# A change to a kernel

A Trainium2 kernel in raw Bass. Each change is traced through the code before it is run; then its result is given, and at the end why.

## The inputs

From the reference program:

~~~python
kernel_name = 'mk_gnn_preln_d4_gnn_r32_c58b31'
~~~

The reference program's inputs, by name, type and shape:

~~~text
x: float32 [50000, 128]
src: int32 [25000]
dst: int32 [25000]
edge_type_9: int32 [25000]
L0_gnn_W_msg: float32 [128, 128]
L0_gnn_b_msg: float32 [128]
L0_gnn_edge_embed: float32 [9, 128]
L0_gnn_W_ih: float32 [384, 128]
L0_gnn_W_hh: float32 [384, 128]
L0_gnn_b_ih: float32 [384]
L0_gnn_b_hh: float32 [384]
L1_gnn_W: float32 [128, 128]
L1_gnn_virtual_node: float32 [1, 128]
L2_gnn_coeffs_t: float32 [3]
L2_gnn_lin_weight: float32 [3, 128, 128]
L2_gnn_lin_bias: float32 [3, 128]
L2_gnn_att_src: float32 [3, 1, 4, 32]
L2_gnn_att_dst: float32 [3, 1, 4, 32]
L3_gnn_W1_l: float32 [128, 128]
L3_gnn_b1: float32 [128]
L3_gnn_W1_r: float32 [128, 128]
L3_gnn_W2_l: float32 [128, 128]
L3_gnn_b2: float32 [128]
L3_gnn_W2_r: float32 [128, 128]
~~~

## The kernel

This version passes the check below. Parts that the changes do not touch are left out, as marked.

~~~python
import concourse.bass as bass
from concourse import mybir
from concourse.alu_op_type import AluOpType as ALU
from contextlib import ExitStack
F32 = mybir.dt.float32
I32 = mybir.dt.int32
BF16 = mybir.dt.bfloat16
F16 = mybir.dt.float16
U8 = mybir.dt.uint8
ACT = mybir.ActivationFunctionType
AX_X = mybir.AxisListType.X
P = 128
D = 128
NODES = 50000
EDGES = 25000
GROUP = 4
W = GROUP * D
GROUPS = -(-NODES // W)
TILES = GROUPS * GROUP
NODES_PAD = TILES * P
COLS = -(-EDGES // P)
EDGES_PAD = COLS * P
# ... lines 23 to 28 stand in the diff
TYPE_STEPS = 7
HEADS = 4
HD = D // HEADS
XT_W = D + HEADS
SUMS = COLS * XT_W
# ... lines 34 to 37 left out
class Ctx:
    def __init__(self, nc, stack):
        self.nc, self.stack = nc, stack
    def sb(self, name, shape, dt=F32):
        return self.stack.enter_context(self.nc.sbuf_tensor(name, shape, dt))
    def ps(self, name, shape, dt=F32):
        return self.stack.enter_context(self.nc.psum_tensor(name, shape, dt))
def stepper(eng, sem, count):
    def step(ins):
        count[0] += 1
        ins.then_inc(sem, 1)
        eng.wait_ge(sem, count[0])
    return step
def rows(table, q, width=D):
    return table[q * W:(q + 1) * W, :].rearrange("(p j) d -> p (j d)", p=P)
def tile(t, j):
    return t[:, j * D:(j + 1) * D]
# ... lines 55 to 61 stand in the diff
    n_rows = values.shape[0]
    r, b, f, o = (c[k][0:n_rows, 0:width] for k in ("rest", "part_b", "part_f", "chosen"))
    step(v.tensor_copy(r, values))
    for n in range(SPLIT):
# ... lines 66 to 73 left out
def first_edges(nc, A, K):
    S = K["sem"]
    with ExitStack() as st:
# ... lines 77 to 81 left out
        tri = c.sb("tri", [P, P]); tri_x = c.sb("tri_x", [P, P]); top = c.sb("top_row", [P, P]); full = c.sb("full", [P, P])
        run = c.sb("tile_run", [P, COLS]); base = c.sb("tile_base", [P, COLS])
        typ_i = c.sb("typ_i", [HALF, 2 * P], I32); typ_b = c.sb("typ_b", [HALF, 2 * P], BF16)
        kind = c.sb("type_of_row", [STACK, 1]); part = c.sb("part_of_row", [STACK, SPLIT])
        emb = c.sb("emb", [STACK, D]); bm = c.sb("b_msg", [STACK, D]); emb_s = c.sb("emb_split", [STACK, D], BF16)
        sp_t = {"rest": c.sb("sp_rest", [STACK, D]), "part_b": c.sb("sp_b", [STACK, D], BF16),
                "part_f": c.sb("sp_f", [STACK, D]), "chosen": c.sb("sp_o", [STACK, D])}
# ... lines 89 to 95 stand in the diff
        lo_h = c.sb("e0_low_hot", [P, 2, W], BF16); hi_h = c.sb("e0_high_sign", [P, 2, GROUP, TILES + 1], BF16)
        bs = c.sb("e0_bn", [P, 2, GROUP, 6]); mv = c.sb("e0_mv", [P, 2, GROUP, 2]); sd = c.sb("e0_sd", [P, 2, GROUP])
        rs = c.sb("e0_rs", [P, 2, GROUP]); nm = c.sb("e0_nm", [P, 2, GROUP])
        has = c.sb("has_edge", [P, TILES]); cum = c.sb("signs_summed", [P, TILES + 1]); place = c.sb("place", [P, TILES]); place_t = c.sb("place_t", [98, GROUP * P], U8)
        pT = [c.ps(f"e0_pT{b}", [P, W]) for b in range(2)]; pM = [c.ps(f"e0_pM{b}", [P, W]) for b in range(2)]
        pS = [c.ps(f"e0_pS{b}", [P, W]) for b in range(2)]; pH = c.ps("e0_hist", [P, TILES + 1])
        pX = c.ps("e0_prefix", [P, TILES])
        Z = K["sums"]
# ... lines 104 to 110 stand in the diff
                 (b_ih[:], A["b_ih"]), (b_hh[:], A["b_hh"]), (K["w_ih"][:], A["w_ih"]), (K["w_hh"][:], A["w_hh"])]
        @block.sync
        def _(sp):
            for t, src in urgent:
                sp.dma_start(t, src).then_inc(S["ids_loaded"], 16)
            for t, src in loads:
                sp.dma_start(t, src).then_inc(S["loaded"], 16)
            sp.wait_ge(S["types_clipped"], 1)
            sp.dma_start(K["types_d"].rearrange("(q n) -> q n", q=HALF), typ_b[:]).then_inc(S["types_stored"], 16)
            sp.wait_ge(S["types_stored"], 16)
            for n in range(STEPS // TYPE_STEPS):
                b = n % 2
                if n >= 2:
                    sp.wait_ge(S["type_hot"], (n - 1) * TYPE_STEPS)
                a = n * TYPE_STEPS * W
                sp.dma_start(ty[:, b, :], K["types_d"][a:a + TYPE_STEPS * W].partition_broadcast(STACK)
                             ).then_inc(S["types_in"][b], 16)
            sp.wait_ge(S["places_turned"], 1)
            sp.dma_start(K["place_d"].rearrange("(b q n) -> q b n", b=GROUP, q=98),
                         place_t[:].rearrange("q (b n) -> q b n", b=GROUP)).then_inc(S["places_stored"], 16)
            sp.wait_ge(S["places_stored"], 16)
        @block.gpsimd
        def _(pool):
            pool.memset(nought[:], 0.0).then_inc(S["e0_nought"], 1)
            pool.wait_ge(S["rows_known"], 1)
            for i in range(COLS):
                s, j = divmod(i, GROUP)
                k = s % DEEP
                if j == 0 and s >= DEEP:
                    pool.wait_ge(S["e0_normed"], (s - DEEP + 1) * GROUP)
                pool.indirect_dma_start(g[:, k * GROUP + j, :], None, A["x"],
                                        bass.IndirectOffsetOnAxis(K["src_row"][:, i:i + 1], 0),
                                        bounds_check=NODES_PAD - 1, oob_is_err=False).then_inc(S["gathered"][k], 16)
        @block.vector
        def _(v):
# ... lines 146 to 167 left out
            v.tensor_copy(K["src_row"][:], tmp[:, 0, :]).then_inc(S["rows_known"], 1)
            v.tensor_scalar(edge[:], four[:, 1, :], -1.0, -0.5, ALU.mult, ALU.add)
            step(v.tensor_scalar(K["dst_row"][:], tmp[:, 1, :], float(NODES_PAD - 1), None, ALU.min))
            step(v.tensor_copy(prv[:], prv_i[:]))
            step(v.tensor_tensor(first[:], prv[:], val[:, 1, :], ALU.is_equal))
            step(v.tensor_scalar(first[:], first[:], -1.0, 1.0, ALU.mult, ALU.add))
            v.wait_ge(S["loaded"], 16 * len(loads))
            v.tensor_tensor(first[:], first[:], K["valid"][:], ALU.mult).then_inc(S["first_known"], 1)
            step(v.tensor_scalar(typ_i[:], typ_i[:], 0.0, float(TYPES_USED - 1), ALU.max, ALU.min))
            v.tensor_copy(typ_b[:], typ_i[:]).then_inc(S["types_clipped"], 1)
# ... lines 178 to 183 stand in the diff
            step(v.tensor_copy(K["seg_row"][:], tmp[:, 0, :]))
            step(v.tensor_copy(tmp[:, 1, :], pM[0][:, 0:COLS]))
            step(v.scalar_tensor_tensor(tmp[:, 0, :], tmp[:, 1, :], 1.0, pT[1][:, 0:COLS], ALU.add, ALU.subtract))
            step(v.tensor_tensor(tmp[:, 0, :], tmp[:, 0, :], K["valid"][:], ALU.mult))
            step(v.tensor_scalar(K["seg"][:], tmp[:, 0, :], -1.0, None, ALU.add))
            step(v.tensor_copy(seg16[:], K["seg"][:]))
# ... lines 190 to 193 left out
            regs = [v.alloc_register(f"e0_seg{j}") for j in range(GROUP)]
            def add_sums(s):
                at = offsets(v, regs, K["seg_row"], s * GROUP, EDGES_PAD)
# ... lines 197 to 212 left out
            def stats(s):
                b, k = s % 2, s % DEEP
                v.wait_ge(S["gathered"][k], 64 * (s // DEEP + 1))
# ... lines 216 to 226 left out
            for s in range(STEPS + 4):
# ... lines 228 to 239 left out
                if 0 <= s - 1 < STEPS:
                    m = s - 1
                    n, r = divmod(m, TYPE_STEPS)
                    v.wait_ge(S["types_in"][n % 2], 16 * (n // 2 + 1))
# ... lines 244 to 256 left out
            step(v.tensor_copy(K["win_row"][:], place[:]))
# ... lines 258 to 263 left out
        def _(act):
            act.wait_ge(S["e0_nought"], 1)
            for s in range(STEPS):
                act.activation(Z[:, s * W:(s + 1) * W], nought[:], ACT.Identity).then_inc(S["cleared"], 1)
# ... lines 268 to 276 left out
            def turned(s):
# ... lines 278 to 280 left out
                act.activation(hT[:, s % 2, :], pT[s % 2][:], ACT.Identity).then_inc(S["e0_hT"], 1)
            def message(s):
# ... lines 283 to 285 left out
                act.activation(msg[:, s % 2, :], pM[s % 2][:], ACT.Identity).then_inc(S["e0_msg"], 1)
# ... lines 287 to 293 left out
            def deviation(s):
# ... lines 295 to 298 left out
                act.activation(sd[:, b, :], mv[:, b, :, 1], ACT.Sqrt, bias=K["eps"][:, 0:1]).then_inc(S["e0_sd"], 1)
# ... lines 300 to 309 left out
        @block.tensor
        def _(pe):
# ... lines 312 to 317 stand in the diff
                b = s % 2
                pe.wait_ge(S["e0_hT"], s + 1)
# ... lines 320 to 361 left out
            pe.matmul(pH[:, 0:TILES], tri_x[:], has[:], start=True, stop=True).then_inc(S["node_prefix"], 1)
# ... lines 363 to 366 left out
TYPES_USED = 9
def gru_nodes(nc, A, K):
    S = K["sem"]
    with ExitStack() as st:
        c = Ctx(nc, st)
        IN, WIN, WIDE = 11, 3, 4 * W
# ... lines 373 to 375 left out
        nm = c.sb("gru_nm", [P, 2, 2, GROUP]); half = c.sb("gru_minus_half", [P, 2, GROUP])
# ... lines 377 to 379 left out
        h1 = c.sb("gru_h1", [P, 3, W])
        pA, pW, pB, pR, pH, pI, pZ, pO = (c.ps(f"gru_p{k}", [P, W]) for k in "AWBRHIZO")
        Z = K["sums"]
        sx, sl, sw, so, sh = (S[n] for n in ("node_x_in", "place_in", "gru_win_in", "node_x_out", "node_h_out"))
        block = st.enter_context(nc.Block())
        Q = GROUPS
        @block.sync
        def _(sp):
            regs = [[sp.alloc_register(f"gru_win{b}{j}") for j in range(GROUP)] for b in range(2)]
            def load(q):
                if q >= 4:
                    sp.wait_ge(S["gru_mv0"], q - 3)
                if q >= IN:
                    sp.wait_ge(S["node_h"], q - IN + 1)
                    sp.wait_ge(so[(q - IN) % 3], 16 * ((q - IN) // 3 + 1))
                sp.dma_start(x[:, q % IN, :], rows(A["x"], q)).then_inc(sx[q % 4], 16)
            def load_places(n):
# ... lines 397 to 399 left out
                sp.dma_start(lr[:, n % 2, 0:wide], K["place_d"][n * WIDE:n * WIDE + wide].partition_broadcast(P)).then_inc(sl[n % 2], 16)
            def load_windows(q):
                at = offsets(sp, regs[q % 2], K["win_row"], q * GROUP, EDGES_PAD)
                if q >= WIN:
                    sp.wait_ge(S["node_win_turned"], q - WIN + 1)
                for j in range(GROUP):
                    sp.dma_start(tile(win[:, q % WIN, :], j), Z[:, bass.ds(at[j], P)]).then_inc(sw[q % WIN], 16)
            def store(q):
                sp.wait_ge(S["node_xo"], q + 1)
                if q >= 3:
                    sp.wait_ge(so[q % 3], 16 * (q // 3))
                sp.dma_start(rows(K["x1"], q), x[:, q % IN, :]).then_inc(so[q % 3], 16)
            def store_h(q):
                sp.wait_ge(S["node_h"], q + 1)
                sp.dma_start(rows(K["h1"], q), h1[:, q % 3, :]).then_inc(sh[q % 3], 16)
# ... lines 415 to 425 left out
            for k in range(3):
                sp.wait_ge(so[k], 16 * ((Q - 1 - k) // 3 + 1))
                sp.wait_ge(sh[k], 16 * ((Q - 1 - k) // 3 + 1))
        @block.gpsimd
        def _(pool):
# ... lines 431 to 451 left out
            def mix(q):
# ... lines 453 to 456 left out
                pool.tensor_tensor(hw[:, b, :], hT[:, q % 3, :], g[:, b, :], ALU.subtract).then_inc(S["gru_d"], 1)
# ... lines 458 to 683 left out
def edge_sums(nc, A, K, tag, table, side, scaled=False):
    S = K["sem"]
    at0 = K["edge_passes"] * STEPS
    K["edge_passes"] += 1
    uses = {k: K["gathers"][k] for k in range(DEEP)}
# ... lines 689 to 691 left out
    with ExitStack() as st:
# ... lines 693 to 695 left out
        g = c.sb(n("rows"), [P, DEEP * GROUP, D]); oh = c.sb(n("hot"), [P, 2, W]); nought = c.sb(n("nought"), [P, W])
# ... lines 697 to 702 left out
        Z = K["sums"]
        in_s, add_s, out_s = S["edge_node_in"], S["pair_in"], S["side_out"]
        turned_s, sT_s, prod_s, done_s = (S[f"side_{m}"] for m in ("turned", "T", "product", "done"))
        block = st.enter_context(nc.Block())
        Q = GROUPS
        N0 = K["side_passes"] * GROUPS
# ... lines 709 to 711 left out
        def _(sp):
            def load(q):
                if q >= R:
                    sp.wait_ge(turned_s, N0 + q - R + 1)
                if q >= 4:
                    sp.wait_ge(in_s[(N0 + q) % 4], 16 * ((N0 + q) // 4))
                sp.dma_start(sr[:, q % R, :], rows(s_rows, q)).then_inc(in_s[(N0 + q) % 4], 16)
                if sa is not None:
                    if q >= R:
                        sp.wait_ge(done_s, N0 + q - R + 1)
                    if q >= 4:
                        sp.wait_ge(add_s[(A0 + q) % 4], 16 * ((A0 + q) // 4))
                    sp.dma_start(sa[:, q % R, :], rows(K["x3"], q)).then_inc(add_s[(A0 + q) % 4], 16)
            def store(q):
                sp.wait_ge(done_s, N0 + q + 1)
                sp.dma_start(rows(s_out, q), so[:, (N0 + q) % 3, :]).then_inc(out_s[(N0 + q) % 3], 16)
            for q in range(Q + 5):
                if q < Q:
                    load(q)
                if q >= 5:
                    store(q - 5)
            for k in range(3):
                sp.wait_ge(out_s[k], 16 * ((N0 + Q - 1 - k) // 3 + 1))
        @block.gpsimd
        def _(pool):
            pool.memset(nought[:], 0.0).then_inc(S["nought_set"], 1)
            for i in range(COLS):
                s, j = divmod(i, GROUP)
                k = s % DEEP
                if j == 0 and s >= DEEP:
                    pool.wait_ge(S["summed"], at0 + s - DEEP + 1)
                pool.indirect_dma_start(g[:, k * GROUP + j, :], None, table,
                                        bass.IndirectOffsetOnAxis(K["src_row"][:, i:i + 1], 0),
                                        bounds_check=NODES_PAD - 1, oob_is_err=False).then_inc(S["gathered"][k], 16)
        @block.vector
        def _(v):
            regs = [v.alloc_register(n(f"seg{j}")) for j in range(GROUP)]
# ... lines 749 to 763 left out
            def add_sums(s):
                at = offsets(v, regs, K["seg_row"], s * GROUP, EDGES_PAD)
# ... lines 766 to 775 left out
            def side_add(q):
# ... lines 777 to 780 left out
                if how == "table":
                    v.wait_ge(add_s[(A0 + q) % 4], 16 * ((A0 + q) // 4 + 1))
                    v.tensor_tensor(so[:, o, :], pY[b][:], sa[:, q % R, :], ALU.add).then_inc(done_s, 1)
# ... lines 784 to 803 left out
        def _(act):
            act.wait_ge(S["nought_set"], K["side_passes"])
            def clear(s):
                act.activation(Z[:, s * W:(s + 1) * W], nought[:], ACT.Identity).then_inc(S["cleared"], 1)
            def copy_T(q):
# ... lines 809 to 811 left out
                if how != "totals":
                    act.activation(sT[:, q % 2, :], pT[q % 2][:], ACT.Identity).then_inc(sT_s, 1)
                elif q < Q - 1:
                    act.activation(sT[:, q % 2, :], pT[q % 2][:], ACT.Identity, accum_out=node_sum[:, q:q + 1]).then_inc(sT_s, 1)
# ... lines 816 to 820 left out
            def copy_out(q):
# ... lines 822 to 824 left out
                act.activation(so[:, (N0 + q) % 3, :], pY[q % 2][:], ACT.Identity).then_inc(done_s, 1)
# ... lines 826 to 837 left out
        def _(pe):
            if how == "totals":
                gat_products(pe, K)
            def sums(s):
                b, k = s % 2, s % DEEP
                pe.wait_ge(S["gathered"][k], uses[k] + 64 * (s // DEEP + 1))
# ... lines 844 to 875 left out
def gat_matrices(v, K):
    S, G = K["sem"], K["gat_in"]
    step = stepper(v, S["gat_vector"], [0])
# ... lines 879 to 890 left out
    bias = G["bias"]
# ... lines 892 to 897 left out
def gat_products(pe, K):
    S, G = K["sem"], K["gat_in"]
    pe.wait_ge(S["gat_ready"], 1)
    pe.matmul(G["pu"][:, 0:2 * HEADS], G["w2"][:], G["ab"][:, D:D + 2 * HEADS], start=True, stop=True)
    pe.matmul(G["pu"][:, 2 * HEADS:4 * HEADS + D], G["bias_bc"][:], G["ab"][:], start=True, stop=True).then_inc(S["gat_products"], 1)
def gin_nodes(nc, A, K):
    S = K["sem"]
    with ExitStack() as st:
        c = Ctx(nc, st)
        IN, QN, WIDE = 12, 8, 4 * W
        x = c.sb("gin_x", [P, IN, W]); q1 = c.sb("gin_q1", [P, QN, W]); lr = c.sb("gin_place", [P, 2, WIDE], U8)
        win = c.sb("gin_win", [P, 2, W]); zr = c.sb("gin_zr", [P, 2, W]); pl = c.sb("gin_hot", [P, 2, W])
        v3 = c.sb("gin_v3", [P, SPLIT]); vw = c.sb("gin_vw", [SPLIT, D]); vw_wide = c.sb("gin_vw_wide", [SPLIT, W], BF16)
# ... lines 911 to 917 stand in the diff
        Q, N0 = GROUPS, GROUPS
# ... lines 919 to 926 stand in the diff
                sp.dma_start(x[:, q % IN, :], rows(K["x1"], q)).then_inc(sx[(N0 + q) % 4], 16)
                if q >= QN:
                    sp.wait_ge(S["node_xo"], N0 + q - QN + 1)
                sp.dma_start(q1[:, q % QN, :], rows(K["q1"], q)).then_inc(sq[q % 4], 16)
            def load_places(n):
                if n >= 2:
                    sp.wait_ge(S["node_hot"], N0 + 4 * n - 4)
                wide = min(WIDE, NODES_PAD - n * WIDE)
# ... lines 935 to 964 stand in the diff
                if q >= 2:
                    v.wait_ge(S["node_spread"], N0 + q - 1)
                v.tensor_scalar(pl[:, q % 2, :], lr[:, n % 2, m * W:(m + 1) * W], K["row_no"][:, 0:1], None, ALU.is_equal
                                ).then_inc(S["node_hot"], 1)
            def result(q):
                t, o = q1[:, q % QN, :], x[:, q % IN, :]
                v.wait_ge(S["node_spread"], N0 + q + 1)
                v.wait_ge(sq[q % 4], 16 * (q // 4 + 1))
                v.tensor_tensor(t, t, pB[q % 2][:], ALU.add).then_inc(S["gin_sum"], 1)
                v.wait_ge(S["gin_sum"], q + 1)
                v.wait_ge(sx[(N0 + q) % 4], 16 * ((N0 + q) // 4 + 1))
# ... lines 976 to 981 stand in the diff
            split_bf16(v, step, vw_wide[:, 0:D], vw[:], K["mask3"][:], D, scratch)
# ... lines 983 to 1005 stand in the diff
                    ins = pe.matmul(tile(pW[b], j), tile(win[:, b, :], j), K["w1"][:], start=True, stop=True)
                ins.then_inc(S["node_win_turned"], 1)
            def spread(q):
                b = q % 2
                if q >= 2:
                    pe.wait_ge(S["gin_sum"], q - 1)
# ... lines 1012 to 1018 left out
            pe.wait_ge(S["gin_v3"], 1)
            pe.matmul(pV[:], v3[:], K["w1"][:], start=True, stop=True).then_inc(S["gin_vw"], 1)
            window(0)
            pe.wait_ge(S["gin_bias"], 1)
            for q in range(Q):
                if q + 1 < Q:
                    window(q + 1)
                spread(q)
def gat_rows(nc, A, K):
# ... lines 1028 to 1038 stand in the diff
        pX = [[c.ps(f"gat_pX{b}{m}", [P, 2, XT_W]) for m in range(2)] for b in range(2)]
        G = K["sums"][:].rearrange("p (i w) -> p i w", w=XT_W)
        block = st.enter_context(nc.Block())
        @block.gpsimd
        def _(pool):
            for i in range(COLS):
                s, j = divmod(i, GROUP)
# ... lines 1046 to 1062 stand in the diff
                    ins = v.bn_aggr(mv[:, b, j, :], bs[:, b, j, :])
                ins.then_inc(S["gat_mv"], 1)
            def scale(s):
                b = s % 2
                v.wait_ge(S["gat_sd"], s + 1)
                if s >= 2:
                    v.wait_ge(S["gat_normed"], s - 1)
                v.reciprocal(rs[:, b, :], sd[:, b, :]).then_inc(S["gat_rs"], 1)
                v.wait_ge(S["gat_rs"], s + 1)
                v.scalar_tensor_tensor(nm[:, b, :], mv[:, b, :, 0], -1.0, rs[:, b, :], ALU.mult, ALU.mult).then_inc(S["gat_nm"], 1)
            for s in range(STEPS):
                stats(s)
                scale(s)
        @block.scalar
        def _(act):
            def deviation(s):
                b = s % 2
                act.wait_ge(S["gat_mv"], s + 1)
                if s >= 2:
# ... lines 1082 to 1093 stand in the diff
                act.wait_ge(S["gat_turned"], s + 1)
                if s >= 2:
                    act.wait_ge(S["gat_product"], s - 1)
                for m in range(2):
                    ins = act.activation(hT[:, s % 2, m * W:(m + 1) * W], pT[s % 2][m][:], ACT.Identity)
                ins.then_inc(S["gat_hT"], 1)
# ... lines 1100 to 1114 left out
        def _(pe):
            def turn(s):
                pe.wait_ge(S["gat_normed"], s + 1)
                if s >= 2:
                    pe.wait_ge(S["gat_hT"], s - 1)
# ... lines 1120 to 1122 left out
            def product(s):
                pe.wait_ge(S["gat_hT"], s + 1)
# ... lines 1125 to 1138 left out
def gat_weights(nc, A, K):
    S = K["sem"]
    H, N, L = HEADS, HALF, 2 * P
    with ExitStack() as st:
# ... lines 1143 to 1150 left out
        G = K["sums"][:].rearrange("p (i w) -> p i w", w=XT_W)
        block = st.enter_context(nc.Block())
        turns = [0]
        @block.sync
        def _(sp):
            for n, name in enumerate(("prv_r", "dst_r", "nxt_r")):
                sp.dma_start(ids[:, n, :], A[name]).then_inc(S["gw_loaded"], 16)
# ... lines 1158 to 1228 left out
        def _(act):
            act.wait_ge(S["gw_diff"], 1)
            act.activation(ex[:, 0:H, :], A_[:], ACT.Exp).then_inc(S["gw_exp"], 1)
        @block.tensor
        def _(pe):
            ident = K["ident"]
            pe.wait_ge(S["gw_alpha"], 1)
            for h in range(H):
                for m in range(2):
                    ins = pe.transpose(pA[h // 2][:, h % 2, m * P:(m + 1) * P], al[:, h, m, :], ident[:])
            ins.then_inc(S["gw_alpha_turned"], 1)
            for turn, n in ((1, H), (2, H), (3, CHANNELS), (4, CHANNELS)):
                pe.wait_ge(S["gw_ends"], turn)
                pe.transpose(pL[0:n, 0, :], small[:, 0, 0:n], ident[0:N, 0:N])
                pe.transpose(pL[0:n, 1, :], small[:, 1, 0:n], ident[0:N, 0:N]).then_inc(S["gw_ends_turned"], 1)
                pe.wait_ge(S["gw_line"], turn)
                pe.transpose(pC[:, 0:n], line[0:n, 1, 0:N], ident[0:n, 0:n]).then_inc(S["gw_carry"], 1)
            pe.wait_ge(S["gw_weights"], 1)
            for h in range(CHANNELS):
                for m in range(2):
                    ins = pe.transpose(pO[h // 2][:, h % 2, m, :], ex[:, h, m * P:(m + 1) * P], ident[0:N, 0:N])
            ins.then_inc(S["gw_weights_turned"], 1)
def gat_sums(nc, A, K):
    S = K["sem"]
    at0 = K["edge_passes"] * STEPS
    K["edge_passes"] += 1
    with ExitStack() as st:
# ... lines 1256 to 1258 left out
        Z = K["sums"]
        G = Z[:].rearrange("p (i w) -> p i w", w=XT_W)
        block = st.enter_context(nc.Block())
        @block.gpsimd
        def _(pool):
            for s in range(STEPS):
                i = s * GROUP
                if s >= 3:
                    pool.wait_ge(S["summed"], at0 + s - 2)
                pool.tensor_tensor(wr[:, s % 3, :].rearrange("p (i h e) -> p i h e", i=GROUP, h=HEADS),
                                   G[:, i:i + GROUP, 0:D].rearrange("p i (h e) -> p i h e", h=HEADS),
                                   K["weight"][:, i:i + GROUP, :].unsqueeze(3).to_broadcast([P, GROUP, HEADS, HD]), ALU.mult
                                   ).then_inc(S["gs_weighted"], 1)
        @block.scalar
        def _(act):
            for s in range(STEPS):
                act.wait_ge(S["gs_weighted"], s + 1)
                act.activation(Z[:, s * W:(s + 1) * W], K["nought"][:], ACT.Identity).then_inc(S["cleared"], 1)
            act.wait_ge(S["gs_weighted"], STEPS)
            act.activation(Z[:, EDGES_PAD:EDGES_PAD + P], K["nought"][:, 0:P], ACT.Identity).then_inc(S["gs_end_cleared"], 1)
        @block.vector
        def _(v):
            regs = [[v.alloc_register(f"gs_seg{b}{j}") for j in range(GROUP)] for b in range(2)]
            at = {}
# ... lines 1283 to 1306 left out
        def _(pe):
            for s in range(STEPS):
                b = s % 2
                pe.wait_ge(S["gs_weighted"], s + 1)
                pe.wait_ge(S["hot"], at0 + s + 1)
                if s >= 2:
                    pe.wait_ge(S["added"], (at0 + s - 1) * GROUP)
                for j in range(GROUP):
                    ins = pe.matmul(tile(pS[b], j), tile(wr[:, s % 3, :], j), tile(oh[:, b, :], j), start=True, stop=True)
                ins.then_inc(S["summed"], 1)
def spread_nodes(nc, A, K, tag, added, out, w=None, relu=False, norm=None):
    S = K["sem"]
    with ExitStack() as st:
        c = Ctx(nc, st)
        IN, WIDE = 12, 4 * W
        n = lambda s: f"{tag}_{s}"
        x = c.sb(n("x"), [P, IN, W]); lr = c.sb(n("place"), [P, 2, WIDE], U8)
        win = c.sb(n("win"), [P, 2, W]); zr = c.sb(n("zr"), [P, 2, W]); pl = c.sb(n("hot"), [P, 2, W])
# ... lines 1325 to 1332 left out
        Z = K["sums"]
        block = st.enter_context(nc.Block())
        Q, stage = GROUPS, K["node_passes"]
        N0, L0 = stage * GROUPS, (stage - 1) * GROUPS
        K["node_passes"] += 1
        @block.sync
        def _(sp):
            def load(q):
                if q >= IN:
                    sp.wait_ge(out_s[(N0 + q - IN) % 3], 16 * ((N0 + q - IN) // 3 + 1))
                    if norm is not None:
                        sp.wait_ge(h_s, L0 + q - IN + 1)
                if q >= 4:
                    sp.wait_ge(x_s[(N0 + q) % 4], 16 * ((N0 + q) // 4))
                sp.dma_start(x[:, q % IN, :], rows(added, q)).then_inc(x_s[(N0 + q) % 4], 16)
            def load_places(m):
# ... lines 1349 to 1351 left out
                sp.dma_start(lr[:, m % 2, 0:wide], K["place_d"][m * WIDE:m * WIDE + wide].partition_broadcast(P)).then_inc(l_s[m % 2], 16)
            def store(q):
                sp.wait_ge(xo_s, N0 + q + 1)
                if q >= 3:
                    sp.wait_ge(out_s[(N0 + q) % 3], 16 * ((N0 + q) // 3))
                sp.dma_start(rows(out, q), x[:, q % IN, :]).then_inc(out_s[(N0 + q) % 3], 16)
            def store_h(q):
                sp.wait_ge(h_s, L0 + q + 1)
                sp.dma_start(rows(norm, q), hn[:, q % 3, :]).then_inc(hout_s[(L0 + q) % 3], 16)
# ... lines 1361 to 1374 left out
        def _(pool):
            regs = [pool.alloc_register(n(f"win{j}")) for j in range(GROUP)]
            for q in range(Q):
                at = offsets(pool, regs, K["win_row"], q * GROUP, EDGES_PAD)
                if q >= 2:
                    pool.wait_ge(turned_s, N0 + q - 1)
                for j in range(GROUP):
                    ins = pool.tensor_copy(tile(win[:, q % 2, :], j), Z[:, bass.ds(at[j], P)])
                ins.then_inc(win_s, 1)
        @block.vector
        def _(v):
# ... lines 1386 to 1409 left out
            def scale(q):
# ... lines 1411 to 1416 left out
                v.scalar_tensor_tensor(nm[:, b, :], mv[:, b, :, 0], -1.0, rs[:, b, :], ALU.mult, ALU.mult).then_inc(nm_s, 1)
# ... lines 1418 to 1428 left out
        def _(act):
            def window(q):
# ... lines 1431 to 1434 left out
                act.activation(zr[:, b, :], pW[b][:], ACT.Identity).then_inc(zr_s, 1)
            def deviation(q):
# ... lines 1437 to 1440 left out
                act.activation(sd[:, b, :], mv[:, b, :, 1], ACT.Sqrt, bias=K["eps"][:, 0:1]).then_inc(sd_s, 1)
# ... lines 1442 to 1450 left out
            def positive(q):
                act.wait_ge(yo_s, q + 1)
                act.activation(x[:, q % IN, :], x[:, q % IN, :], ACT.Relu).then_inc(xo_s, 1)
# ... lines 1454 to 1492 left out
e0_nought e0_signs has_known node_prefix places_known places_in_rows e0_turned e0_hT e0_msg
gru_ve gru_half gru_mv_set gru_hn_v gru_nm0 gru_h_turned gru_hn gru_n gru_d gru_z gru_e gru_turned_back gru_new gru_bn0
# ... lines 1495 to 1505 stand in the diff
        c = Ctx(nc, st)
        def newsem(name):
            return st.enter_context(nc.semaphore(name))
        S = {name: newsem(name) for name in SEMS}
        for name, count in SLOTS.items():
            S[name] = [newsem(f"{name}{k}") for k in range(count)]
        K = {"sem": S, "edge_passes": 1, "node_passes": 2, "side_passes": 0, "gathers": {k: 64 * len(range(k, STEPS, DEEP)) for k in range(DEEP)}}
# ... lines 1513 to 1519 stand in the diff
                                ("b1_bc", [P, D], F32), ("b2_wide", [SPLIT, W], BF16), ("mask3", [SPLIT, SPLIT], F32),
                                ("w1l", [P, D], F32), ("w1r", [P, D], F32), ("w2l", [P, D], F32), ("w2r", [P, D], F32),
                                ("inv_deg", [P, COLS], F32)):
# ... lines 1523 to 1528 stand in the diff
            K[name] = dram(name, [NODES_PAD, D])
        first_edges(nc, A, K)
        gru_nodes(nc, A, K)
        with ExitStack() as s1:
            c1 = Ctx(nc, s1)
            G = {"lw": c1.sb("lw", [P, 3, D]), "lwt": c1.sb("lwt", [P, 3, D]), "w2": c1.sb("w2", [P, D]), "coef": c1.sb("coef", [P, 3]),
                 "cols": c1.sb("att_cols", [P, 3, 3]), "acol": c1.sb("acol", [P, 3]), "blk": c1.sb("blk", [P, HEADS]),
                 "ab": c1.sb("ab", [P, D + 2 * HEADS]), "bias_bc": c1.sb("bias_bc", [P, P]), "bias": c1.sb("bias3", [SPLIT, XT_W]),
# ... lines 1537 to 1541 left out
            loads = [(G["lw"][:], A["lin_w"]), (G["lwt"][:], A["lin_wt"]), (G["coef"][:], A["coef"].partition_broadcast(P)),
# ... lines 1543 to 1546 left out
            K["gat_loads"] = len(loads)
            with nc.Block() as block:
                @block.sync
                def _(sp):
                    for t, src in loads:
# ... lines 1552 to 1560 stand in the diff
                @block.vector
                def _(v):
                    v.memset(K["nought"][:], 0.0)
            gat_rows(nc, A, K)
            gat_weights(nc, A, K)
            gat_sums(nc, A, K)
        spread_nodes(nc, A, K, "gn", K["x2"], K["x3"], norm=K["h3"])
        edge_sums(nc, A, K, "e3", K["h3"], (K["h3"], K["w1r"], K["p3"], "bias"), scaled=True)
        spread_nodes(nc, A, K, "s1", K["p3"], K["g1"], w=K["w1l"], relu=True)
        edge_sums(nc, A, K, "e4", K["g1"], (K["g1"], K["w2r"], K["y3"], "table"), scaled=True)
        spread_nodes(nc, A, K, "s2", K["y3"], out, w=K["w2l"])
def kernel(**inputs):
    import numpy as np
# ... lines 1574 to 1587 left out
    arrays = {
        "x": x.reshape(GROUPS, GROUP, P, D).transpose(0, 2, 1, 3).reshape(NODES_PAD, D),
        "src": by_tile(np.pad(a["src"], (0, pad_e))), "dst": by_tile(dst[1:-1]), "prv": by_tile(dst[:-2]),
        "dst_r": by_row(dst[1:-1]), "prv_r": by_row(dst[:-2]), "nxt_r": by_row(dst[2:]),
        "etype": by_row(np.pad(a["edge_type_9"], (0, pad_e))),
        "valid": by_tile((e < EDGES).astype(np.float32)),
        "ident": np.eye(P, dtype=np.float32),
# ... lines 1595 to 1600 stand in the diff
        "mask3": np.eye(SPLIT, dtype=np.float32),
        "emb": np.tile(np.pad(a["L0_gnn_edge_embed"], ((0, TYPES - TYPES_USED), (0, 0))), (SPLIT, 1)),
# ... lines 1603 to 1615 left out
    A = {k[3:]: nc.dram_tensor(k, v.shape, mybir.dt.from_np(v.dtype), kind="ExternalInput").ap()
# ... lines 1617 to 1622 left out
~~~

## The check

Each version is built for the chip and then run in the instruction-level simulator with its race detector on. The run must end, and the outputs must be finite and agree with the reference within bounds. A version can fail by a data race, a semaphore race, a deadlock, NaN or inf, wrong values, a read of memory that it has not written, or a refusal by the build. The simulator fills memory that was never written with NaN and refuses most reads of bytes that still belong to an earlier tile. The race detector takes semaphore waits and drains, with what follows from them, as order. Queue order serves between TensorE's matmuls and transposes, except in the row-tile case below; on another engine it does not order a compute instruction's write after an earlier compute instruction's read, whatever the distance. It also counts as data races, when nothing orders them, two engines on one PSUM bank and 32-partition quadrant, reads included; two matmuls from different row tiles of one tiling mode into one bank and quadrant; and two Pool instructions in which different Q7 cores both read or both write the same 16 partitions, the cores being counted from each operand's start partition. A wait on an engine's compute instruction covers its earlier compute instructions. Most reads of SBUF or PSUM bytes last written under another tensor's name are refused, padding included.

## Change 1, to the kernel above

~~~diff
--- before.py
+++ after.py
@@ -23,6 +23,8 @@
 STEPS = COLS // GROUP
 HALF = COLS // 2
 DEEP = 5
+KEPT = 20
+RING = 3
 TYPES = 16
 SPLIT = 3
 STACK = SPLIT * TYPES
@@ -55,7 +57,7 @@
 def places_in(stage, n):
     return 16 * (stage * (13 if n % 2 == 0 else 12) + n // 2 + 1)
 def offsets(eng, regs, row, first, top):
-    eng.reg_load(regs, row[0:1, first:first + GROUP])
+    eng.reg_load(regs, row[0:1, first:first + len(regs)])
     return [eng.snap(r, min_val=0, max_val=top) for r in regs]
 def split_bf16(v, step, out, values, mask, width, c):
     rest, part_b, part_f = c["rest"], c["part_b"], c["part_f"]
@@ -89,7 +91,7 @@
         w_msg = c.sb("w_msg", [D, D]); b_ih = c.sb("b_ih", [P, 3]); b_hh = c.sb("b_hh", [P, 3])
         tio = c.sb("iota_tiles", [P, TILES + 1], F16); lio = c.sb("iota_low", [P, P], F16)
         low16 = c.sb("low16", [P, COLS], F16); seg16 = c.sb("seg16", [P, COLS], F16); edge = c.sb("minus_high", [P, COLS])
-        nought = c.sb("e0_nought", [P, W])
+        nought = c.sb("e0_nought", [P, W]); end_row = c.sb("end_row", [P, P])
         g = c.sb("e0_rows", [P, DEEP * GROUP, D]); h = c.sb("e0_h", [P, 2, W]); hT = c.sb("e0_hT", [P, 2, W])
         msg = c.sb("e0_msg", [P, 2, W]); oh = c.sb("e0_hot", [P, 2, W]); ty = c.sb("e0_types", [STACK, 2, TYPE_STEPS * W], BF16)
         th = c.sb("e0_type_hot", [STACK, 2, W], BF16)
@@ -104,7 +106,7 @@
         vec = [0]
         block = st.enter_context(nc.Block())
         urgent = [(ids[:, 0, :], A["src"]), (ids[:, 1, :], A["dst"]), (prv_i[:], A["prv"])]
-        loads = [(tri[:], A["tri"]), (tri_x[:], A["tri_x"]), (top[:], A["top"]), (K["valid"][:], A["valid"]),
+        loads = [(tri[:], A["tri"]), (tri_x[:], A["tri_x"]), (top[:], A["top"]), (end_row[:], A["end"]), (K["valid"][:], A["valid"]),
                  (typ_i[:], A["etype"]), (kind[:], A["kind"]), (part[:], A["part"]), (emb[:], A["emb"]),
                  (bm[:], A["b_msg"].partition_broadcast(STACK)), (w_msg[:], A["w_msg"]), (K["ident"][:], A["ident"]),
                  (tio[:], A["iota_t"]), (lio[:], A["iota_l"]), (K["iota"][:], A["iota"]), (K["row_no"][:], A["row_no"]),
@@ -178,6 +180,8 @@
             step(v.tensor_tensor(emb[:], emb[:], bm[:], ALU.add))
             split_bf16(v, step, emb_s[:], emb[:], part[:], D, sp_t)
             v.wait_ge(S["prefix"], 1)
+            step(v.tensor_scalar(tmp[:, 0, :], pM[1][:, 0:COLS], float(GROUPS - 1), 1.0, ALU.min, ALU.add))
+            step(v.tensor_copy(K["groups_needed"][:], tmp[:, 0, :]))
             step(v.tensor_tensor_scan(run[:], one[:, 0:COLS], pT[0][:, 0:COLS], 0.0, ALU.mult, ALU.add))
             step(v.tensor_tensor(base[:], run[:], pT[0][:, 0:COLS], ALU.subtract))
             step(v.scalar_tensor_tensor(tmp[:, 0, :], pT[1][:, 0:COLS], -1.0, base[:], ALU.add, ALU.add))
@@ -312,6 +316,7 @@
             pe.wait_ge(S["first_known"], 1)
             pe.matmul(pT[0][:, 0:COLS], full[:], first[:], start=True, stop=True)
             pe.matmul(pT[1][:, 0:COLS], top[:], first[:], start=True, stop=True)
+            pe.matmul(pM[1][:, 0:COLS], end_row[:], quo[:, 1, :], start=True, stop=True)
             pe.matmul(pM[0][:, 0:COLS], tri[:], first[:], start=True, stop=True).then_inc(S["prefix"], 1)
             pe.wait_ge(S["e0_ready"], 1)
             def messages(s):
@@ -911,7 +916,7 @@
         scratch = {"rest": c.sb("g_rest", [SPLIT, D]), "part_b": c.sb("g_b", [SPLIT, D], BF16),
                    "part_f": c.sb("g_f", [SPLIT, D]), "chosen": c.sb("g_o", [SPLIT, D])}
         pW = [c.ps(f"gin_pW{b}", [P, W]) for b in range(2)]; pB = [c.ps(f"gin_pB{b}", [P, W]) for b in range(2)]
-        pV = c.ps("gin_pV", [SPLIT, D])
+        pV = c.ps("gin_pV", [SPLIT, D]); ring = c.sb("gin_dst_rows", [P, RING, W])
         Z = K["sums"]
         sx, sq, sl, so = (S[m] for m in ("node_x_in", "pair_in", "place_in", "node_x_out"))
         block = st.enter_context(nc.Block())
@@ -919,8 +924,6 @@
         @block.sync
         def _(sp):
             def load(q):
-                if q >= IN:
-                    sp.wait_ge(so[(N0 + q - IN) % 3], 16 * ((N0 + q - IN) // 3 + 1))
                 if q >= 4:
                     sp.wait_ge(sx[(N0 + q) % 4], 16 * ((N0 + q) // 4))
                     sp.wait_ge(sq[q % 4], 16 * (q // 4))
@@ -935,30 +938,53 @@
                 sp.dma_start(lr[:, n % 2, 0:wide], K["place_d"][n * WIDE:n * WIDE + wide].partition_broadcast(P)).then_inc(sl[n % 2], 16)
             def store(q):
                 sp.wait_ge(S["node_xo"], N0 + q + 1)
-                if q >= 3:
-                    sp.wait_ge(so[(N0 + q) % 3], 16 * ((N0 + q) // 3))
                 sp.dma_start(rows(K["x2"], q), x[:, q % IN, :]).then_inc(so[(N0 + q) % 3], 16)
-            for q in range(-5, Q + 3):
+            def landed(q):
+                sp.wait_ge(so[(N0 + q) % 3], 16 * ((N0 + q) // 3 + 1))
+                sp.sem_inc(S["x2_landed"], 1)
+            for q in range(-5, Q + 5):
                 if 0 <= q + 5 < Q:
                     if (q + 5) % 4 == 0:
                         load_places((q + 5) // 4)
                     load(q + 5)
+                if 0 <= q - 5 < Q:
+                    landed(q - 5)
                 if 0 <= q - 2 < Q:
                     store(q - 2)
-            for k in range(3):
-                sp.wait_ge(so[k], 16 * ((N0 + Q - 1 - k) // 3 + 1))
         @block.gpsimd
         def _(pool):
-            regs = [pool.alloc_register(f"gin_win{j}") for j in range(GROUP)]
-            for q in range(Q):
-                at = offsets(pool, regs, K["win_row"], q * GROUP, EDGES_PAD)
-                if q >= 2:
-                    pool.wait_ge(S["node_win_turned"], N0 + q - 1)
-                for j in range(GROUP):
-                    ins = pool.tensor_copy(tile(win[:, q % 2, :], j), Z[:, bass.ds(at[j], P)])
-                ins.then_inc(S["node_win"], 1)
+            def gather(t):
+                last = pool.value_load(K["groups_needed"][0:1, t * GROUP + GROUP - 1:(t + 1) * GROUP], min_val=1, max_val=GROUPS)
+                pool.wait_ge(S["x2_landed"], last)
+                if t >= KEPT + RING:
+                    pool.wait_ge(S["dst_out"][t % RING], 16 * ((t - KEPT) // RING))
+                for j in range(GROUP):
+                    i = t * GROUP + j
+                    out = K["dst_kept"][:, t, :] if t < KEPT else ring[:, t % RING, :]
+                    pool.indirect_dma_start(tile(out, j), None, K["x2"],
+                                            bass.IndirectOffsetOnAxis(K["dst_row"][:, i:i + 1], 0),
+                                            bounds_check=NODES_PAD - 1, oob_is_err=False).then_inc(S["dst_rows"][t % RING], 16)
+            def store(t):
+                pool.wait_ge(S["dst_rows"][t % RING], 64 * (t // RING + 1))
+                pool.dma_start(K["x2_dst"][t * P:(t + 1) * P, :], ring[:, t % RING, :]).then_inc(S["dst_out"][t % RING], 16)
+            for t in range(STEPS + 1):
+                if t < STEPS:
+                    gather(t)
+                if t - 1 >= KEPT:
+                    store(t - 1)
+            for k in range(RING):
+                pool.wait_ge(S["dst_rows"][k], 64 * len(range(k, STEPS, RING)))
+                pool.wait_ge(S["dst_out"][k], 16 * len([t for t in range(KEPT, STEPS) if t % RING == k]))
         @block.vector
         def _(v):
+            regs = [v.alloc_register(f"gin_win_v{j}") for j in range(GROUP // 2)]
+            def windows(q):
+                at = offsets(v, regs, K["win_row"], q * GROUP + GROUP // 2, EDGES_PAD)
+                if q >= 2:
+                    v.wait_ge(S["node_win_turned"], N0 + q - 1)
+                for m, j in enumerate(range(GROUP // 2, GROUP)):
+                    ins = v.tensor_copy(tile(win[:, q % 2, :], j), Z[:, bass.ds(at[m], P)])
+                ins.then_inc(S["gin_win_v"], 1)
             def places(q):
                 n, m = divmod(q, 4)
                 v.wait_ge(sl[n % 2], places_in(1, n))
@@ -976,6 +1002,8 @@
                 v.scalar_tensor_tensor(o, t, 0.0, o, ALU.max, ALU.add).then_inc(S["node_xo"], 1)
             step = stepper(v, S["gin_vector"], [0])
             v.tensor_copy(v3[:], K["v_col"][:].to_broadcast([P, SPLIT])).then_inc(S["gin_v3"], 1)
+            windows(0)
+            windows(1)
             places(0)
             v.wait_ge(S["gin_vw"], 1)
             step(v.tensor_copy(vw[:], pV[:]))
@@ -983,23 +1011,38 @@
             step(v.tensor_copy(vw_wide[:, D:2 * D], vw_wide[:, 0:D]))
             v.tensor_copy(vw_wide[:, 2 * D:W], vw_wide[:, 0:2 * D]).then_inc(S["gin_bias"], 1)
             for q in range(Q + 1):
+                if q + 2 < Q:
+                    windows(q + 2)
                 if q + 1 < Q:
                     places(q + 1)
                 if q >= 1:
                     result(q - 1)
         @block.scalar
         def _(act):
+            regs = [act.alloc_register(f"gin_win_a{j}") for j in range(GROUP // 2)]
+            def windows(q):
+                at = offsets(act, regs, K["win_row"], q * GROUP, EDGES_PAD)
+                if q >= 2:
+                    act.wait_ge(S["node_win_turned"], N0 + q - 1)
+                for j in range(GROUP // 2):
+                    ins = act.activation(tile(win[:, q % 2, :], j), Z[:, bass.ds(at[j], P)], ACT.Identity)
+                ins.then_inc(S["node_win"], 1)
+            windows(0)
+            windows(1)
             for q in range(Q):
                 b = q % 2
                 act.wait_ge(S["node_win_turned"], N0 + q + 1)
                 if q >= 2:
                     act.wait_ge(S["node_spread"], N0 + q - 1)
                 act.activation(zr[:, b, :], pW[b][:], ACT.Identity).then_inc(S["node_zr"], 1)
+                if q + 2 < Q:
+                    windows(q + 2)
         @block.tensor
         def _(pe):
             def window(q):
                 b = q % 2
                 pe.wait_ge(S["node_win"], q + 1)
+                pe.wait_ge(S["gin_win_v"], q + 1)
                 if q >= 2:
                     pe.wait_ge(S["node_zr"], N0 + q - 1)
                 for j in range(GROUP):
@@ -1028,11 +1071,11 @@
     S = K["sem"]
     uses = {k: K["gathers"][k] for k in range(DEEP)}
     for s in range(STEPS):
-        K["gathers"][s % DEEP] += 128
+        K["gathers"][s % DEEP] += 64
     with ExitStack() as st:
         c = Ctx(nc, st)
         BOTH = 2 * GROUP
-        g = c.sb("gat_rows_in", [P, DEEP * BOTH, D]); h = c.sb("gat_h", [P, 2, 2 * W]); hT = c.sb("gat_hT", [P, 2, 2 * W])
+        g = c.sb("gat_rows_in", [P, DEEP * GROUP, D]); gd = c.sb("gat_dst_in", [P, RING, W]); h = c.sb("gat_h", [P, 2, 2 * W]); hT = c.sb("gat_hT", [P, 2, 2 * W])
         bs = c.sb("gat_bn", [P, 2, BOTH, 6]); mv = c.sb("gat_mv", [P, 2, BOTH, 2]); sd = c.sb("gat_sd", [P, 2, BOTH])
         rs = c.sb("gat_rs", [P, 2, BOTH]); nm = c.sb("gat_nm", [P, 2, BOTH])
         pT = [[c.ps(f"gat_pT{b}{m}", [P, W]) for m in range(2)] for b in range(2)]
@@ -1046,17 +1089,29 @@
                 k = s % DEEP
                 if j == 0 and s >= DEEP:
                     pool.wait_ge(S["gat_normed"], s - DEEP + 1)
-                for m, row in enumerate((K["src_row"], K["dst_row"])):
-                    pool.indirect_dma_start(g[:, k * BOTH + m * GROUP + j, :], None, K["x2"],
-                                            bass.IndirectOffsetOnAxis(row[:, i:i + 1], 0),
-                                            bounds_check=NODES_PAD - 1, oob_is_err=False).then_inc(S["gathered"][k], 16)
+                pool.indirect_dma_start(g[:, k * GROUP + j, :], None, K["x2"],
+                                        bass.IndirectOffsetOnAxis(K["src_row"][:, i:i + 1], 0),
+                                        bounds_check=NODES_PAD - 1, oob_is_err=False).then_inc(S["gathered"][k], 16)
+        @block.sync
+        def _(sp):
+            for s in range(KEPT, STEPS):
+                k = s % RING
+                if s >= KEPT + RING:
+                    sp.wait_ge(S["gat_normed"], s - RING + 1)
+                sp.dma_start(gd[:, k, :], K["x2_dst"][s * P:(s + 1) * P, :]).then_inc(S["dst_in"][k], 16)
+        def edge_rows(s, j):
+            if j < GROUP:
+                return g[:, (s % DEEP) * GROUP + j, :]
+            return tile(K["dst_kept"][:, s, :] if s < KEPT else gd[:, s % RING, :], j - GROUP)
         @block.vector
         def _(v):
             def stats(s):
                 b, k = s % 2, s % DEEP
-                v.wait_ge(S["gathered"][k], uses[k] + 128 * (s // DEEP + 1))
+                v.wait_ge(S["gathered"][k], uses[k] + 64 * (s // DEEP + 1))
+                if s >= KEPT:
+                    v.wait_ge(S["dst_in"][s % RING], 16 * len([t for t in range(KEPT, s + 1) if t % RING == s % RING]))
                 for j in range(BOTH):
-                    ins = v.bn_stats(bs[:, b, j, :], g[:, k * BOTH + j, :])
+                    ins = v.bn_stats(bs[:, b, j, :], edge_rows(s, j))
                 ins.then_inc(S["gat_bn"], 1)
                 v.wait_ge(S["gat_bn"], s + 1)
                 for j in range(BOTH):
@@ -1082,12 +1137,12 @@
                     act.wait_ge(S["gat_rs"], s - 1)
                 act.activation(sd[:, b, :], mv[:, b, :, 1], ACT.Sqrt, bias=K["eps"][:, 0:1]).then_inc(S["gat_sd"], 1)
             def normed(s):
-                b, k = s % 2, s % DEEP
+                b = s % 2
                 act.wait_ge(S["gat_nm"], s + 1)
                 if s >= 2:
                     act.wait_ge(S["gat_turned"], s - 1)
                 for j in range(BOTH):
-                    ins = act.activation(tile(h[:, b, :], j), g[:, k * BOTH + j, :], ACT.Relu, bias=nm[:, b, j:j + 1],
+                    ins = act.activation(tile(h[:, b, :], j), edge_rows(s, j), ACT.Relu, bias=nm[:, b, j:j + 1],
                                          scale=rs[:, b, j:j + 1])
                 ins.then_inc(S["gat_normed"], 1)
             def turned(s):
@@ -1495,11 +1550,11 @@
 gru_mv0 gru_rs0 gru_r gru_gate_h gru_t gru_gate_i gru_u gru_hT gru_gate_z gru_aT gru_gate_r
 summed added hot cleared nought_set e1_edge_sum e1_vector gat_vector gat_loaded gat_ready gat_products
 node_xo node_h node_hot node_win node_win_turned node_spread node_bn node_mv node_sd node_rs node_nm node_zr node_sum
-gin_sum gin_v3 gin_vw gin_bias gin_vector side_turned side_T side_product side_done
+gin_sum gin_win_v x2_landed gin_v3 gin_vw gin_bias gin_vector side_turned side_T side_product side_done
 gat_turned gat_product gat_hT gat_kept gat_normed gat_bn gat_mv gat_sd gat_rs gat_nm
 gw_loaded gw_vector gw_ends gw_ends_turned gw_line gw_carry gw_alpha gw_alpha_turned gw_diff gw_exp gw_weights gw_weights_turned
 gs_weighted gs_end_cleared""".split()
-SLOTS = dict(types_in=2, gathered=DEEP, gru_win_in=3, place_in=2, edge_node_in=4, pair_in=4, node_x_in=4, node_x_out=3,
+SLOTS = dict(types_in=2, gathered=DEEP, dst_in=RING, dst_rows=RING, dst_out=RING, gru_win_in=3, place_in=2, edge_node_in=4, pair_in=4, node_x_in=4, node_x_out=3,
              node_h_out=3, side_out=3)
 def program(nc, A, out):
     with ExitStack() as st:
@@ -1513,7 +1568,7 @@
         for name, shape, dt in (("sums", [P, SUMS], F32), ("ident", [P, P], F32), ("eps", [P, 1], F32),
                                 ("valid", [P, COLS], F32), ("iota", [P, P], F32),
                                 ("row_no", [P, 1], F32), ("src_row", [P, COLS], I32), ("dst_row", [P, COLS], I32),
-                                ("seg", [P, COLS], F32), ("seg_row", [P, COLS], I32), ("win_row", [P, TILES], I32),
+                                ("seg", [P, COLS], F32), ("seg_row", [P, COLS], I32), ("win_row", [P, TILES], I32), ("groups_needed", [P, COLS], I32),
                                 ("w_ih", [P, 3 * D], F32), ("w_hh", [P, 3 * D], F32), ("b_rz", [P, 2], F32), ("b_n", [P, 2], F32),
                                 ("one3", [SPLIT, P], BF16), ("w1", [P, D], F32), ("vn", [P, 1], F32), ("v_col", [P, 1], F32),
                                 ("w_cat", [P, XT_W], F32), ("w_ad", [P, HEADS], F32), ("xt_bias", [SPLIT, XT_W], BF16),
@@ -1523,6 +1578,7 @@
             K[name] = c.sb(name, shape, dt)
         def dram(name, shape, dt=F32):
             return nc.dram_tensor(name, shape, dt, kind="Internal").ap()
+        K["x2_dst"] = dram("x2_dst", [STEPS * P, W])
         K["types_d"] = dram("types_d", [EDGES_PAD], BF16)
         K["place_d"] = dram("place_d", [NODES_PAD], U8)
         for name in ("x1", "h1", "q1", "x2", "x3", "h3", "p3", "g1", "y3"):
@@ -1552,9 +1608,10 @@
                         sp.dma_start(t, src).then_inc(S["gat_loaded"], 16)
                     sp.wait_ge(S["gat_loaded"], 16 * len(loads))
             edge_sums(nc, A, K, "e1", K["h1"], (K["h1"], K["w1"], K["q1"], "totals"))
-        gin_nodes(nc, A, K)
         with ExitStack() as s2:
             c2 = Ctx(nc, s2)
+            K["dst_kept"] = c2.sb("dst_kept", [P, KEPT, W])
+            gin_nodes(nc, A, K)
             K["weight"] = c2.sb("edge_weight", [P, COLS, HEADS])
             K["nought"] = c2.sb("nought", [P, W])
             with nc.Block() as block:
@@ -1595,6 +1652,7 @@
         "iota": np.tile(np.arange(P, dtype=np.float32), (P, 1)), "iota_l": np.tile(np.arange(P, dtype=np.float16), (P, 1)),
         "iota_t": np.tile(np.arange(TILES + 1, dtype=np.float16), (P, 1)), "row_no": q.astype(np.float32)[:, None],
         "tri": (q[:, None] <= q[None, :]).astype(np.float32), "tri_x": (q[:, None] < q[None, :]).astype(np.float32),
+        "end": np.repeat((q == P - 1).astype(np.float32)[:, None], P, 1),
         "top": np.repeat((q == 0).astype(np.float32)[:, None], P, 1),
         "kind": (np.arange(STACK) % TYPES).astype(np.float32)[:, None],
         "part": (np.arange(STACK)[:, None] // TYPES == np.arange(SPLIT)[None, :]).astype(np.float32),
~~~

### Trace

1. The hunks in order:
- Constants KEPT=20 and RING=3 are added. `offsets` loads `len(regs)` values.
- first_edges gains `end_row`, one more load, a matmul into pM[1], and two Vector steps that write K["groups_needed"].
- gin_nodes gains `ring` [P,3,512]. SP loses three groups of waits and gains `landed`, which increments x2_landed.
- Pool drops the window copies. It now gathers destination rows into dst_kept or ring and spills ring to x2_dst.
- Window copies go to ScalarE (j=0,1, node_win) and VectorE (j=2,3, gin_win_v). PE waits on both.
- gat_rows gathers only source rows (64 per step). It reads destination rows from dst_kept or from `gd`, which SP fills on dst_in.
- Two semaphores, three SLOTS triples, one K tensor, one DRAM tensor and the "end" input are added. gin_nodes moves inside s2, after dst_kept.

2. Sizes. COLS=196, STEPS=49, GROUPS=98, N0=98. With 4 columns per step, `K["dst_row"][:, i:i + 1]` reaches i=195, the last column.

3. groups_needed. `end` is 1 only in row 127, so the matmul broadcasts partition 127 of `quo[:, 1, :]`. PE runs it after first_known, and VectorE increments that after waiting for all of `16 * len(loads)`, end_row included. VectorE reads pM[1] after prefix, which is incremented by a later matmul. The next PE work on pM[1] follows `pe.wait_ge(S["e0_ready"], 1)`. The line that increments e0_ready is left out. The write to `tmp[:, 0, :]` follows older readers whose later VectorE neighbours were waited on through `step`. The operand is one PSUM tensor with an SBUF output, which is legal.

4. Does that number cover every destination of a step? `prv`/`first`/segments imply edges sorted by destination, so partition 127 of column 4t+3 holds the greatest. The lines that form quo are left out. The min with 97 plus 1 matches the clamp of dst_row to NODES_PAD-1, which lies in group 97. x2_landed ends at 98, so even the largest wait is met.

5. The removed SP waits:
- At loop q=3, store(1) has no same-slot predecessor in this pass. At q=5, `landed(0)` waits so[98%3=2] for 16*(98//3+1)=528, then store(3) uses the same slot 2. Each slot has one store in flight.
- Load(q+5) reuses x slot (q-7)%12, and landed(q-7) was passed at loop q-2. That replaces the first removed wait.
- The tail runs to q=102, so landed(97) is waited on. That replaces the final waits.

6. Does sem_inc race with the data? It follows a wait for the store's full count on the same sequencer. The Trainium skill's DMA page says the full increment means the data has landed. All increments of x2_landed come from SP, so `pool.wait_ge(S["x2_landed"], last)` can be met only by completed prefixes.

7. Can a gather race with a later x2 store? Steps read groups below `last`, and stores in flight are to groups at or past the landed count. The byte ranges differ if indices are taken as executed. A detector that counted the whole table as read would object; the printed rules speak of accesses to the same memory. This stays a risk.

8. Ring slots and counts. Gathers 0 to 19 go to dst_kept. store(20) waits dst_rows[2] at 64*7: t=2,5,...,20 makes seven. gather(23) waits dst_out[2] at 16*((23-20)//3)=16, which is store(20). gather(26) needs 32, after store(23). store(48) waits slot 0 at 64*17, which is t=0,3,...,48. A later gather on a slot is issued only after the earlier store's wait, so no foreign increment fills a count. The final waits use the same totals.

9. Windows. windows(q) overwrites win[q%2] after node_win_turned N0+q-1, which is the turn of q-2. Start: windows(0) and (1) precede every cross wait. PE runs `window(0)`, then waits gin_bias; VectorE supplies it without needing window(1). Middle: VectorE's windows(4) at q=2 needs PE's window(2), which needs windows(2) from both engines. ScalarE issues its half after zr(0), VectorE at q=0. spread(1) then releases places(3). Last: windows(97) is issued at q=95 on both. No cycle arises.

10. Legality of the new copies. The ScalarE and VectorE reads of Z at most reach 25088+128=25216 of 25872 columns. Both halves write disjoint columns of win and read SBUF. PE's two waits cover both.

11. gat_rows. gathered grows 64 per step and K["gathers"] follows with 64, so the later edge_sums starts from the right base. `g` slot reuse waits gat_normed s-4, after ScalarE's read, which itself follows VectorE's stats. gd at s=23 waits gat_normed 21, the end of step 20. dst_in at s=20 is 16, at s=48 (slot 0: 21,...,48) 160. ScalarE sees the data through gat_nm. dst_kept slots 0 to 19 were all written under that name and Pool waited for them; x2_dst rows from 20*P on likewise.

12. Space in gin. The K tensors: sums 103488 and the rest 16356, together 119844. dst_kept is 40960. gin: x 24576, q1 16384, lr, win, zr, pl 16384, ring 6144, small ones 3340, together 66828. The sum is 227632 bytes. Against 224 KiB (229376) 1744 are left, less than one more 2048-byte kept step. Against 208 KiB (212992) it is 14640 over. The Trainium skill's SBUF page gives about 208 KiB after a 16 KiB descriptor scratch. Whether the builder object here keeps that reserve is decided in left-out lines. KEPT=20 is exactly the most that 224 KiB allows, as if sized to that bound.

13. gat_rows totals about 200 KB and fits either bound. gat_weights cannot be totalled. Semaphores gain 11; the visible ones stay under the 256 on the core, of which some are reserved.

14. Weighing. The synchronisation closes everywhere it is printed. The foremost danger is the SBUF total, met at build if the scratch is reserved in full; next is the treatment of indirect reads of x2 beside its stores. The riskiest new access is the early gather from x2, closed by `pool.wait_ge(S["x2_landed"], last)`. The sizing fits 224 KiB so tightly that it appears fitted to the space available, so a pass is the more likely result, with a build refusal the main alternative.

Verdict before the run: it passes the check (chance of passing: 62 in 100).

### Result

The version was refused by the build.

~~~text
AssertionError: ran out of SBUF while allocating tensor gin_zr (dt.float32[128, 2, 512]); need 4096B, have 2528B (base=226816, top=229344)
  line 1677, in kernel: program(nc, A, out)
  line 1614, in program: gin_nodes(nc, A, K)
  line 914, in gin_nodes: win = c.sb("gin_win", [P, 2, W]); zr = c.sb("gin_zr", [P, 2, W]); pl = c.sb("gin_hot", [P, 2, W])
  line 44, in sb: return self.stack.enter_context(self.nc.sbuf_tensor(name, shape, dt))
~~~

## Trying a fix

Steps 12 and 14 found this as the main danger. The message puts `gin_zr` at base 226816 under a top of 229344. From `gin_zr` through `ring`, gin still needs 17696 bytes, which reaches 244512, or 15168 too many. Seven kept steps free only 14336 bytes; eight free 16384, so `KEPT = 20` must become 12.

~~~diff
--- before.py
+++ after.py
@@ -24,5 +24,5 @@
 HALF = COLS // 2
 DEEP = 5
-KEPT = 20
+KEPT = 12
 RING = 3
 TYPES = 16
~~~

With twelve kept steps gin should end at 228128, 1216 bytes under the top. The ring formulas count from `KEPT`: gather(15) waits for store(12), and store(12) waits for 320, the five gathers of slot 0. The gd loads then start at step 12. Open risks are the left-out tensors of gat_weights, the register-valued wait on x2_landed, and indirect reads of x2 beside its stores, none of which the build had reached or checked. Chance of passing: 77 in 100.

The patched version passed the check.

The run confirms that the build fits and that the synchronisation passes the check at this size; the patched version was not run on a chip. The patch cures the fault and gives up eight kept steps, which now go through `x2_dst`. "so `KEPT = 20` must become 12" is too strong: `IN, QN, WIDE = 12, 8, 4 * W` is another place where bytes could be freed.

## Why change 1 failed

The rule is the Trainium skill's SBUF page: 224 KiB per partition less 16 KiB of descriptor scratch, about 208 KiB usable. All tensors live at once must fit in that. The top of 229344 in the message is only 32 bytes under 224 KiB, so the reserve shows in the base instead. The tensors from `sums` through `gin_win` sum to 209956 bytes, yet `gin_zr` would start at 226816. The 16860 bytes between are the 16384 of scratch and 476 more; that split is inferred from the sizes. Before the change gin_nodes ran outside `s2`, with neither `dst_kept` (40960 bytes) nor `ring` (6144) live, and `K` had no `groups_needed` (784), which left the phase well below the limit.

On a chip. The build refuses this version, so no program exists and nothing reaches a chip.

The trace in hindsight. Step 12 had the answer and set it aside. Its sums are right, "14640 over" against 208 KiB included. It then left the limit open: "Whether the builder object here keeps that reserve is decided in left-out lines." Step 14 went further and read the fit to 224 KiB as a sign that the size was "fitted to the space available". That was assumed. The SBUF page states the 16 KiB reserve for SWDGE descriptors outright, and gin_nodes itself issues Pool DMAs through `pool.indirect_dma_start` and `pool.dma_start`, which use those rings. The patched version keeps the synchronisation and moves only the counts that follow from `KEPT`. It passed, although steps 3, 4 and 7 had left parts of the argument to left-out lines or as a risk.

To carry over. When a change adds an SBUF tensor or lengthens its life, sum in bytes all that is live in each phase it reaches against 224 KiB less the 16 KiB descriptor scratch, and treat an excess over that limit as a refusal, however neatly the total fits 224 KiB.
